# A change to a kernel

A Trainium2 kernel in raw Bass. Each change is traced through the code before it is run; then its result is given, and at the end why.

## The inputs

From the reference program:

~~~python
kernel_name = 'mk_perceiver_d1_seqx_r4_1cd5a0'
~~~

The reference program's inputs, by name, type and shape:

~~~text
x: float32 [4, 64, 256]
ctx_512: float32 [4, 1024, 128]
L0_xattn_Wq: float32 [256, 1024]
L0_xattn_Wk: float32 [128, 1024]
L0_xattn_Wv: float32 [128, 1024]
L0_xattn_Wo: float32 [1024, 256]
L0_xattn_bo: float32 [256]
L0_attn_k: float32 [2048, 256]
L0_attn_v: float32 [2048, 256]
L0_ffn_router_w: float32 [8, 256]
L0_ffn_w1: float32 [8, 256, 1024]
L0_ffn_b1: float32 [8, 1024]
L0_ffn_w2: float32 [8, 1024, 256]
L0_ffn_b2: float32 [8, 256]
~~~

## The kernel

This version passes the check below. Parts that the changes do not touch are left out, as marked.

~~~python
from contextlib import ExitStack
import concourse.bass as bass
from concourse import mybir
F32 = mybir.dt.float32
I32 = mybir.dt.int32
F16 = mybir.dt.float16
ALU = mybir.AluOpType
ACT = mybir.ActivationFunctionType
AX = mybir.AxisListType
P = 128
BANK = 512
EPS = 1e-5
PSCALE = 256.0
WSCALE = 256.0
PARTS = ((0, 0), (0, 1), (1, 0))
def perceiver_kernel(nc, x, ctx_in, wq, wk, wv, wo, bo, bank_k, bank_v, router_w, w1, b1, w2, b2, out):
    B, SEQ, D = x.shape
    KEYS, CD = ctx_in.shape[1:]
    INNER = wq.shape[1]
    HD = 64
    H = INNER // HD
    NBANK = bank_k.shape[0]
    E, _, HID = w1.shape
    CAP = int(SEQ * 2.0 / E) + 1
    TOK = B * SEQ
    NJ = TOK // P
    DC = D // P
    KC = KEYS // P
    MC = INNER // P
    NB = NBANK // P
    HC = HID // P
    TPB = H * SEQ // P
    TILES = B * TPB
    GT = 4
    GROUPS = TILES // GT
    SLOTS = 2 * CAP
    AS = NJ * SLOTS
    RING = 4
    with ExitStack() as stack:
        def sb(name, shape, dt=F32):
            return stack.enter_context(nc.sbuf_tensor(name, shape, dt))
        def sem(name):
            return stack.enter_context(nc.semaphore(name))
# ... lines 44 to 65 left out
        rwT = sb("rwT", [P, DC, E])
        b1_sb = sb("b1_sb", [E * HC, P])
        b1T = sb("b1T", [P, E * HC])
        earlier = sb("earlier", [P, SEQ])
        later = sb("later", [P, SEQ])
        slot_no = sb("slot_no", [P, NJ, AS])
        count17 = sb("count17", [P, CAP], I32)
        bn6 = sb("bn6", [P, NJ, 6])
        mv = sb("mv", [P, NJ, 2])
        vare = sb("vare", [P, NJ])
        rstd = sb("rstd", [P, NJ])
        mhalf = sb("mhalf", [P, 1])
        nmax = sb("nmax", [P, TILES])
        den = sb("den", [P, TILES])
        rden = sb("rden", [P, TILES])
        ssq = sb("ssq", [P, NJ])
        msq = sb("msq", [P, NJ])
        rnorm = sb("rnorm", [P, NJ])
        lmax = sb("lmax", [P, NJ])
        lexp = sb("lexp", [P, NJ, E])
        lsum = sb("lsum", [P, NJ])
        lrec = sb("lrec", [P, NJ])
        prob = sb("prob", [P, NJ, E])
        rank_ge = sb("rank_ge", [P, NJ, E])
        rank_gt = sb("rank_gt", [P, NJ, E])
# ... lines 91 to 97 left out
        aT = region_w[:, :].rearrange("p (m t) -> p m t", m=MC)
        rb = wk_sb[:, 0:BANK]
        def halves(region, n=None):
            return region.bitcast(F16).rearrange("p (w n) -> p w n", w=2)
        qt = halves(region_q[:, :]).rearrange("p w (b h s) -> p w b h s", b=B, h=H)
        ctx_sb = halves(region_c[:, :]).rearrange("p w (b c d) -> p w b c d", b=B, c=KC)
        ctxT = halves(region_x[:, :]).rearrange("p w (n k) -> p w n k", n=2)
        w1_split = halves(region_a[:, :]).rearrange("p w (n c h) -> p w n c h", n=2, c=DC)
        probs = region_p[:, :].rearrange("p (n k) -> p n k", n=3)
        b2_bc = region_p[0:AS, 0:E * D].rearrange("p (e d) -> p e d", e=E)
        pT = halves(region_t[:, :]).rearrange("p w (n c q) -> p w n c q", n=2, c=KC)
        act_bank = region_q[:, :].rearrange("p (j n) -> p j n", j=NJ)
        actT = region_t[:, 4096:8192].rearrange("p (j i t) -> p j i t", j=NJ, i=NB)
        k_sb = region_1[:, :].rearrange("p (i d) -> p i d", i=NB)
        kT = halves(region_k[:, :]).rearrange("p w (c n) -> p w c n", c=DC)
        squares = region_x[:, :]
        xT_split = halves(wk_sb[:, BANK:BANK + DC * TOK]).rearrange("p w (c t) -> p w c t", c=DC)
# ... lines 115 to 118 left out
        def carve(n):
            nonlocal at
            at += n
            return region_k[:, at - n:at]
        own = carve(NJ * E * SLOTS // 2).bitcast(F16).rearrange("p (j e s) -> p j e s", j=NJ, e=E)
        xgT = halves(carve(DC * E * AS)).rearrange("p w (c e s) -> p w c e s", c=DC, e=E)
# ... lines 125 to 135 left out
        ps = stack.enter_context(nc.psum_tensor("ps", [P, 2, 4 * BANK], F32))
        def bank(r, n, width=BANK):
            return ps[:, r, n * BANK:n * BANK + width]
        def score_ps(g):
            return ps[:, 0, (g % 2) * KEYS:(g % 2 + 1) * KEYS]
# ... lines 141 to 163 left out
        gather_dve = sem("gather_dve")
# ... lines 165 to 187 left out
        bank_ps = sem("bank_ps")
# ... lines 189 to 200 left out
        prob_ok = sem("prob_ok")
        spread_ps = sem("spread_ps")
        own_ok = sem("own_ok")
        gather_ps = sem("gather_ps")
        gather_act = sem("gather_act")
        hid_ps = sem("hid_ps")
        hid_in = sem("hid_in")
# ... lines 208 to 217 left out
        SETUP = 2
        extras = {TPB * b + 3: ("ctx", b + 1) for b in range(B - 1)}
        extras.update({TILES - 7 + q: ("k", q) for q in range(4)})
        STEPS = TILES + 2
# ... lines 222 to 226 left out
            if g in extras:
                pair_at[extras[g]] = pairs
                pairs += 1
        def place(h):
            m, r = divmod(h, 2)
            return 2 * (4 * (m // 4) + 2 * (m // 2 % 2) + r) + m % 2
        def even(kind, n):
            return SETUP + 2 * pair_at[kind, n]
        def odd(kind, n):
            return even(kind, n) + 1
        MISC_ORDER = [("r", 0), ("r", 1), ("r", 2), ("r", 3), ("r", 4), ("v", 0), ("v", 1), ("r", 5), ("r", 6), ("r", 7)]
        misc_no = {key: n for n, key in enumerate(MISC_ORDER)}
        block = stack.enter_context(nc.Block())
        @block.sync
        def _(sp):
            def expert(e):
                n = e % RING
                if e < RING:
                    if n == 1:
                        sp.wait_ge(turned, odd("k", 3) + 1)
                    if n == 2:
                        sp.wait_ge(pv_ps, GROUPS)
                    if n == 3:
                        sp.wait_ge(actT_ps, 4 * NJ)
                else:
                    sp.wait_ge(w1_lo, 2 * (e - RING + 1))
                sp.dma_start(w1_sb[n], w1[e].rearrange("(c p) n -> p c n", p=P)).then_inc(w1_in[n], 16)
                if e >= RING:
                    sp.wait_ge(w2_lo, e - RING + 1)
                sp.dma_start(w2_sb[n], w2[e].rearrange("(m p) d -> p m d", p=P)).then_inc(w2_in[n], 16)
            sp.dma_start(x_sb[:, :, :], x.rearrange("(j b) s d -> (b s) j d", j=NJ)).then_inc(x_in, 16)
            wq_v = wq.rearrange("(c p) n -> p c n", p=P)
            sp.dma_start(wq_sb[:, :, 0:BANK], wq_v[:, :, 0:BANK]).then_inc(wq_in[0], 16)
            sp.dma_start(wk_sb[:, :], wk).then_inc(wk_in, 16)
            ctx_v = ctx_in.rearrange("b (p c) d -> b p c d", c=KC)
            sp.dma_start(ctx_in32[:, 0], ctx_v[0]).then_inc(ctx_ld[0], 16)
            sp.dma_start(rw_sb[:, :], router_w).then_inc(rw_in, 16)
            sp.dma_start(b1_sb[:, :], b1.rearrange("e (m p) -> (e m) p", p=P)).then_inc(b1_in, 16)
            sp.dma_start(wq_sb[:, :, BANK:INNER], wq_v[:, :, BANK:INNER]).then_inc(wq_in[1], 16)
            sp.dma_start(bo_bc[:, :], bo.rearrange("(a d) -> a d", a=1).to_broadcast([P, D])).then_inc(bo_in, 16)
            sp.dma_start(ctx_in32[:, 1], ctx_v[1]).then_inc(ctx_ld[1], 16)
            sp.dma_start(wv_sb[:, :], wv).then_inc(wv_in, 16)
            sp.dma_start(wo_sb[:, :, :], wo.rearrange("(m p) d -> p m d", p=P)).then_inc(wo_in, 16)
            sp.dma_start(k_sb, bank_k.rearrange("(p i) d -> p i d", i=NB)).then_inc(k_in, 16)
            sp.dma_start(v_sb[:, :, :], bank_v.rearrange("(p i) d -> p i d", i=NB)).then_inc(v_in, 16)
            expert(0)
            for b in range(2, B):
                sp.wait_ge(ctx_lo, b - 1)
                sp.wait_ge(turned, 2 if b == 2 else odd("ctx", b - 2) + 1)
                sp.dma_start(ctx_in32[:, b % 2], ctx_v[b]).then_inc(ctx_ld[b], 16)
            expert(1)
            sp.wait_ge(turned, odd("p", TILES - 1) + 1)
            sp.dma_start(b2_bc, b2.rearrange("(a e) d -> a e d", a=1).to_broadcast([AS, E, D])).then_inc(b2_in, 16)
            expert(2)
            for e in range(RING - 1, E):
                expert(e)
            out_v = out.rearrange("(j b) s d -> j (b s) d", j=NJ)
            for j in range(NJ):
                sp.wait_ge(fin_ok, j + 1)
                sp.dma_start(out_v[j], fin[:, j]).then_inc(out_done, 16)
            sp.wait_ge(out_done, 16 * NJ)
        @block.gpsimd
        def _(pool):
            steps = 0
            def link(ins):
                nonlocal steps
                steps += 1
                ins.then_inc(pool_step, 1)
                pool.wait_ge(pool_step, steps)
            def power():
                pool.tensor_tensor(rstd[:, lo:hi], vare[:, lo:hi], mhalf[:, 0:1].to_broadcast([P, hi - lo]),
                                   ALU.pow).then_inc(rstd_ok, 1)
            link(pool.memset(mhalf[:, :], -0.5))
            link(pool.memset(ident[:, :], 0.0))
            pool.affine_select(out=ident[:, :], in_=ident[:, :], compare_op=ALU.not_equal, fill=1.0,
                               base=0, pattern=[[-1, P]], channel_multiplier=1).then_inc(consts, 1)
            lo, hi = 0, NJ
            pool.wait_ge(var_ok, 1)
            power()
            def context_lo(b):
                pool.wait_ge(ctx_hi, b + 1)
                pool.tensor_tensor(ctx_sb[:, 1, b], ctx_in32[:, b % 2], ctx_sb[:, 0, b], ALU.subtract).then_inc(ctx_lo, 1)
            def second_lo(e):
                pool.wait_ge(w2_hi, e + 1)
                pool.tensor_tensor(w2_split[e % 3][:, 1], w2_sb[e % RING], w2_split[e % 3][:, 0],
                                   ALU.subtract).then_inc(w2_lo, 1)
            context_lo(0)
            pool.wait_ge(bo_in, 16)
            pool.wait_ge(x_in, 16)
            for j in range(NJ):
                pool.tensor_tensor(x1[:, j], x_sb[:, j], bo_bc[:, :], ALU.add).then_inc(resid, 1)
            for m, sign in ((earlier, 1), (later, -1)):
                link(pool.memset(m[:, :], 1.0))
                for n in range(P // SEQ):
                    rows = m[n * SEQ:(n + 1) * SEQ, :]
                    link(pool.affine_select(out=rows, in_=rows, compare_op=ALU.is_gt, fill=0.0,
                                            base=0, pattern=[[-sign, SEQ]], channel_multiplier=sign))
            link(pool.iota(count17[:, :], pattern=[[1, CAP]], base=0, channel_multiplier=0))
            link(pool.memset(slot_no[:, :, :], -1.0))
            for j in range(NJ):
                for n in range(2):
                    at_ = j * SLOTS + n * CAP
                    link(pool.tensor_copy(slot_no[64 * n:64 * n + 64, j, at_:at_ + CAP], count17[64 * n:64 * n + 64, :]))
            pool.sem_inc(consts, 1)
            for b in range(1, B):
                context_lo(b)
            n = 1
            for j, kind in ((0, "ln"), (0, "bank"), (1, "ln"), (0, "ln"), (1, "bank"), (1, "ln")):
                lo, hi = j, j + 1
                n += 1
                if kind == "ln":
                    pool.wait_ge(var_ok, n)
                    power()
                else:
                    pool.wait_ge(var_ok, n)
                    pool.tensor_tensor(rnorm[:, lo:hi], msq[:, lo:hi], mhalf[:, 0:1], ALU.pow).then_inc(rstd_ok, 1)
                    if j == NJ - 1:
                        second_lo(0)
                        second_lo(1)
            for e in range(2, E):
                second_lo(e)
        @block.tensor
        def _(pe):
            def free_unit(u):
                if u >= 2:
                    pe.wait_ge(turn_dve, u - 1)
            def turn(u, blocks):
                free_unit(u)
                for dst, src, idn in blocks:
                    mm = pe.transpose(dst, src, idn)
                mm.then_inc(turned, 1)
            def turn_pair(u, sources):
                for half in range(2):
                    turn(u + half, [(bank(1, half)[:, n * P:(n + 1) * P], src, ident[:, :])
                                    for n, src in enumerate(sources[half])])
            def turn_ctx(b, u):
                pe.wait_ge(ctx_ld[b], 16)
                turn_pair(u, [[ctx_in32[:, b % 2, c] for c in range(4 * half, 4 * half + 4)] for half in range(2)])
# ... lines 365 to 372 left out
            for m in range(MC):
                mm = pe.transpose(bank(1, 2 + m // 4)[:, (m % 4) * P:(m % 4 + 1) * P], wk_sb[:, m * P:(m + 1) * P], ident[:, :])
                if m % 4 == 3:
                    mm.then_inc(wkT_ps, 1)
            def queries(m, dst):
                for mm_ in (m, m + 1):
                    for c in range(DC):
                        mm = pe.matmul(dst[:, (mm_ % 2) * TOK:(mm_ % 2 + 1) * TOK], wq_sb[:, c, mm_ * P:(mm_ + 1) * P],
                                       xT[:, c, :], start=(c == 0), stop=(c == DC - 1))
                mm.then_inc(q_ps, 1)
            def query_keys(m, dsts):
                for mm_ in (m, m + 1):
                    for r in range(2):
                        mm = pe.matmul(dsts[r].rearrange("p (b q s) -> p b q s", b=B, q=2)[:, :, mm_ % 2, :],
                                       wkT[64 * r:64 * r + 64, mm_, :], qhT[64 * r:64 * r + 64, mm_, :],
                                       start=True, stop=True)
                        if mm_ % 2:
                            mm.then_inc(qk_ps, 1)
# ... lines 391 to 400 left out
            def scores(g):
                b, t = divmod(g, TPB)
                if t == 0:
                    pe.wait_ge(turn_dve, 2 if b == 0 else odd("ctx", b) + 1)
                if g < TPB:
                    pe.wait_ge(qk_lo, max(g + 1, 4 if g < 2 else 0))
                if g >= 2:
                    pe.wait_ge(exped, g - 1)
# ... lines 409 to 414 left out
            def turn_probs(g):
                pe.wait_ge(exped, g + 1)
                turn_pair(even("p", g), [[probs[:, g % 3, c * P:(c + 1) * P] for c in range(4 * half, 4 * half + 4)]
                                         for half in range(2)])
            def spread_recip(k):
                pe.wait_ge(recip, k + 1)
                n = misc_no["r", k]
                if n:
                    pe.wait_ge(misc_act, n)
                else:
                    pe.wait_ge(small_ok, 1)
                if k == 5:
                    pe.wait_ge(x1_ok, 1)
                if k == 6:
                    pe.wait_ge(x1T_ok, 1)
                for q in range(GT):
                    g = GT * k + q
                    mm = pe.transpose(bank(1, MISC)[:, q * P:(q + 1) * P], rden[:, g:g + 1].to_broadcast([P, P]), ident[:, :])
                mm.then_inc(misc_ps, 1)
            def attend(k, c):
                b = k * GT // TPB
                if c == 0:
                    pe.wait_ge(turn_dve, odd("p", GT * k + GT - 1) + 1)
                    pe.wait_ge(ctx_lo, b + 1)
                    if k:
                        pe.wait_ge(attended, k)
                for cw, pw in PARTS:
                    mm = pe.matmul(bank(1, PV), ctx_sb[:, cw, b, c], pT[:, pw, k % 2, c, :],
                                   start=(c == 0 and cw + pw == 0), stop=(c == KC - 1 and cw == 1))
                if c == KC - 1:
                    mm.then_inc(pv_ps, 1)
            def values(j, half):
                if j == 0 and half == 0:
                    pe.wait_ge(wv_in, 16)
                if half == 0:
                    pe.wait_ge(attended, 4 * j + 4)
                if j == 0:
                    dst = bank(1, MISC)
                    pe.wait_ge(misc_act, misc_no["v", half])
                else:
                    dst = bank(1, half)
                    if half == 0:
                        pe.wait_ge(turn_dve, odd("p", TILES - 1) + 1)
                for m in range(4 * half, 4 * half + 4):
                    for r in range(2):
                        h = 2 * m + r
                        mm = pe.matmul(dst[64 * r:64 * r + 64, (m % 4) * P:(m % 4 + 1) * P], wv_sb[:, h * HD:(h + 1) * HD],
                                       oT[:, place(h), j * P:(j + 1) * P], start=True, stop=True)
                mm.then_inc(misc_ps if j == 0 else vp_ps, 1)
            def project(j):
                pe.wait_ge(wo_in, 16)
                if j == 0:
                    pe.wait_ge(misc_act, misc_no["v", 1] + 1)
                else:
                    pe.wait_ge(vp_out, 2)
                    pe.wait_ge(misc_act, len(MISC_ORDER))
                for m in range(MC):
                    mm = pe.matmul(bank(1, MISC)[:, 0:D], aT[:, m, :], wo_sb[:, m, :], start=(m == 0), stop=(m == MC - 1))
                mm.then_inc(wo_ps, 1)
            def turn_x1(j):
                pe.wait_ge(normed, NJ + j + 1)
                dst = bank(1, MISC)
                if j:
                    pe.wait_ge(x1_ok, 2)
                for c in range(DC):
                    mm = pe.transpose(dst[:, c * P:(c + 1) * P], xn[:, j, c * P:(c + 1) * P], ident[:, :])
                mm.then_inc(x1T_ps, 1)
            def bank_scores(j):
                pe.wait_ge(x1T_ok, j + 1)
                if j == 0:
                    pe.wait_ge(turn_dve, odd("k", 3) + 1)
                    pe.wait_ge(exped, TILES)
                else:
                    pe.wait_ge(attended, GROUPS)
                    pe.wait_ge(vp_out, 2)
                for c in range(DC):
                    for xw, kw in PARTS:
                        for n in range(4):
                            mm = pe.matmul(bank(j, n), xT_split[:, xw, c, j * P:(j + 1) * P],
                                           kT[:, kw, c, n * BANK:(n + 1) * BANK],
                                           start=(c == 0 and xw + kw == 0), stop=(c == DC - 1 and xw == 1))
                mm.then_inc(bank_ps, 1)
            def turn_bank(j):
                pe.wait_ge(gelued, j + 1)
                for u in range(4):
                    for n in range(4):
                        i = 4 * u + n
                        mm = pe.transpose(bank(j, u)[:, n * P:(n + 1) * P], act_bank[:, j, i * P:(i + 1) * P], ident[:, :])
                    mm.then_inc(actT_ps, 1)
            def bank_values(j, half):
                pe.wait_ge(v_in, 16)
                pe.wait_ge(actT_act, 2 * j + 2)
                pe.wait_ge(actT_dve, 2 * j + 2)
                for i in range(half * NB // 2, (half + 1) * NB // 2):
                    mm = pe.matmul(bank(j, 0)[:, 0:D], actT[:, j, i, :], v_sb[:, i, :], start=(i == 0), stop=(i == NB - 1))
                if half:
                    mm.then_inc(bank_out, 1)
            def turn_x2(j):
                pe.wait_ge(normed, 2 * NJ + j + 1)
                for c in range(DC):
                    mm = pe.transpose(bank(j, 1)[:, c * P:(c + 1) * P], xn[:, j, c * P:(c + 1) * P], ident[:, :])
                mm.then_inc(x2T_ps, 1)
            def router(j):
                pe.wait_ge(x2T_ok, j + 1)
                for c in range(DC):
                    mm = pe.matmul(bank(j, 1)[:, D:D + E], xT[:, c, j * P:(j + 1) * P], rwT[:, c, :],
                                   start=(c == 0), stop=(c == DC - 1))
                mm.then_inc(logit_ps, 1)
            def spread_prob(j):
                pe.wait_ge(prob_ok, j + 1)
                for e in range(E):
                    dst = bank(j, 2 + e // 4)[:, (e % 4) * P:(e % 4 + 1) * P]
                    pe.transpose(dst, prob[:, j, e:e + 1].to_broadcast([P, P]), ident[:, :])
                    mm = pe.transpose(dst[0:SEQ, SEQ:P], prob[0:SEQ, j, e:e + 1].to_broadcast([SEQ, SEQ]), ident[0:SEQ, 0:SEQ])
                    if e % 4 == 3:
                        mm.then_inc(spread_ps, 1)
            def gather(j):
                pe.wait_ge(own_ok, j + 1)
                pe.wait_ge(xn_lo, j + 1)
                for c in range(DC):
                    for w in range(2):
                        mm = pe.matmul(bank(j, 2 * c + w)[:, 0:E * SLOTS], xn_split[:, w, j, c * P:(c + 1) * P], own[:, j],
                                       start=True, stop=True)
                        mm.then_inc(gather_ps, 1)
            def expert_up(e):
                pe.wait_ge(w1_lo, 2 * (e + 1))
                if e == 0:
                    pe.wait_ge(gather_act, NJ * DC)
                    pe.wait_ge(gather_dve, NJ * DC)
                if e >= 2:
                    pe.wait_ge(hid_in, 2 * (e - 1))
                for m in range(HC):
                    for c in range(DC):
                        for ww, xw in PARTS:
                            mm = pe.matmul(bank(0, 2 * (e % 2) + m // 4)[:, (m % 4) * AS:(m % 4 + 1) * AS],
                                           w1_split[:, ww, e % 2, c, m * P:(m + 1) * P], xgT[:, xw, c, e, :],
                                           start=(c == 0 and ww + xw == 0), stop=(c == DC - 1 and ww == 1))
                    if m % 4 == 3:
                        mm.then_inc(hid_ps, 1)
            def turn_gated(e):
                pe.wait_ge(gated_ok, e + 1)
                if e:
                    pe.wait_ge(gatedT_ok, e)
                for j in range(NJ):
                    mm = pe.transpose(bank(1, 0)[0:AS, j * P:(j + 1) * P], gated[:, e % 2, j, :], ident[:, :])
                mm.then_inc(gatedT_ps, 1)
            def expert_down(e):
                pe.wait_ge(w2_lo, e + 1)
                pe.wait_ge(hid_split, 2 * (e + 1))
                if e:
                    pe.wait_ge(y_ok, e)
                for ww, hw in PARTS:
                    for m in range(HC):
                        mm = pe.matmul(bank(1, 1)[0:AS, 0:D], h_split[:, hw, e % 2, m, :], w2_split[e % 3][:, ww, m, :],
                                       start=(m == 0 and ww + hw == 0), stop=(m == HC - 1 and ww == 1))
                mm.then_inc(y_ps, 1)
            def mix(e):
                pe.wait_ge(y_ok, e + 1)
                pe.wait_ge(gatedT_ok, e + 1)
                for j in range(NJ):
                    mm = pe.matmul(bank(1, 2 + j)[:, 0:D], gatedT[:, e % 2, j * P:(j + 1) * P], y_sb[:, e % 2, :],
                                   start=(e == 0), stop=(e == E - 1))
                mm.then_inc(mixed, 1)
            for g in range(STEPS):
# ... lines 579 to 611 left out
                if g == 29:
                    pe.wait_ge(misc_act, misc_no["r", 5] + 1)
                    turn_x1(0)
                if g in extras:
                    kind, n = extras[g]
                    if kind == "ctx":
                        if n >= 2:
                            pe.wait_ge(scored, TPB * (n - 1))
                        turn_ctx(n, even("ctx", n))
                    else:
                        pe.wait_ge(k_in, 16)
                        turn_pair(even("k", n), [[k_sb[:, 4 * n + q, c * P:(c + 1) * P] for q in range(4)]
                                                 for c in range(DC)])
            bank_scores(0)
            spread_recip(GROUPS - 1)
            for c in range(KC):
                attend(GROUPS - 1, c)
            turn_bank(0)
            values(1, 0)
            values(1, 1)
            project(1)
            bank_values(0, 0)
            bank_values(0, 1)
            turn_x1(1)
            bank_scores(1)
            turn_x2(0)
            router(0)
            turn_bank(1)
            spread_prob(0)
            bank_values(1, 0)
            bank_values(1, 1)
            gather(0)
            turn_x2(1)
            router(1)
            spread_prob(1)
            gather(1)
            expert_up(0)
            turn_gated(0)
            for e in range(E):
                if e + 1 < E:
                    expert_up(e + 1)
                if e:
                    mix(e - 1)
                if e + 1 < E:
                    turn_gated(e + 1)
                expert_down(e)
            mix(E - 1)
        @block.scalar
        def _(act):
            def copy_turned(u, dst, scale=None):
                act.wait_ge(turned, u + 1)
                if scale:
                    act.mul(dst, bank(1, u % 2), scale).then_inc(turn_act, 1)
                else:
                    act.copy(dst, bank(1, u % 2)).then_inc(turn_act, 1)
            def context_hi(b):
                act.wait_ge(ctx_ld[b], 16)
                act.copy(ctx_sb[:, 0, b], ctx_in32[:, b % 2]).then_inc(ctx_hi, 1)
            qk_banks = [bank(0, 2), bank(0, 3), bank(0, 0), bank(0, 1)] + 2 * [bank(1, PV), bank(1, MISC)]
            def qk_hi_part(n):
                act.wait_ge(qk_ps, n + 1)
                act.mul(qt[:, 0, :, 2 * n:2 * n + 2, :], qk_banks[n].rearrange("p (b q s) -> p b q s", b=B, q=2),
                        HD ** -0.5).then_inc(qk_hi, 1)
# ... lines 675 to 680 left out
            for half in range(2):
                copy_turned(half, ctxT[:, 0, 0, half * BANK:(half + 1) * BANK])
            for n in range(4):
                qk_hi_part(n)
            context_hi(0)
            def misc_copy(key, dst):
                act.wait_ge(misc_ps, misc_no[key] + 1)
                if key[0] == "r":
                    act.mul(dst, bank(1, MISC), 1.0 / PSCALE).then_inc(misc_act, 1)
                else:
                    act.copy(dst, bank(1, MISC)).then_inc(misc_act, 1)
            def x1_turned(j):
                act.wait_ge(x1T_ps, j + 1)
                act.copy(xT_split[:, 0, :, j * P:(j + 1) * P], bank(1, MISC, D)).then_inc(x1T_hi, 1)
            def recip_copy(k):
                if k:
                    act.wait_ge(attended, k)
                misc_copy(("r", k), rb)
# ... lines 699 to 733 left out
            def bank_norm(j):
                act.wait_ge(bank_ps, j + 1)
                act.activation(squares, ps[:, j, :], ACT.Square, accum_out=ssq[:, j:j + 1]).then_inc(squared, 1)
            def bank_gelu(j):
                act.wait_ge(squared, j + 1)
                act.wait_ge(rstd_ok, (3, 6)[j])
                act.activation(act_bank[:, j, :], ps[:, j, :], ACT.Gelu, scale=rnorm[:, j:j + 1]).then_inc(gelued, 1)
            def bank_turned(j):
                for u in range(2):
                    act.wait_ge(actT_ps, 4 * j + u + 1)
                    act.copy(actT[:, j, 4 * u:4 * u + 4, :], bank(j, u)).then_inc(actT_act, 1)
            def x2_turned(j):
                act.wait_ge(x2T_ps, j + 1)
                act.copy(xT[:, :, j * P:(j + 1) * P], bank(j, 1, D)).then_inc(x2T_ok, 1)
            def tokens_hi(j):
                act.wait_ge(normed, 2 * NJ + j + 1)
                act.copy(xn_split[:, 0, j, :], xn[:, j, :]).then_inc(xn_hi, 1)
            def router_exp(j):
                act.wait_ge(lmax_ok, j + 1)
                act.activation(lexp[:, j, :], bank(j, 1)[:, D:D + E], ACT.Exp, bias=lmax[:, j:j + 1],
                               accum_out=lsum[:, j:j + 1]).then_inc(lexp_ok, 1)
            def gathered(j):
                for c in range(DC):
                    act.wait_ge(gather_ps, 2 * (DC * j + c) + 1)
                    act.copy(xgT[:, 0, c, :, j * SLOTS:(j + 1) * SLOTS],
                             bank(j, 2 * c)[:, 0:E * SLOTS].rearrange("p (e s) -> p e s", e=E)).then_inc(gather_act, 1)
            def first_hi(e):
                act.wait_ge(w1_in[e % RING], 16 * (e // RING + 1))
                if e >= 2:
                    act.wait_ge(hid_ps, 2 * (e - 1))
                else:
                    act.wait_ge(vp_ps, 2)
                for c in range(DC):
                    act.mul(w1_split[:, 0, e % 2, c], w1_sb[e % RING][:, c], WSCALE).then_inc(w1_hi, 1)
            def second_hi(e):
                act.wait_ge(w2_in[e % RING], 16 * (e // RING + 1))
                if e == 0:
                    act.wait_ge(turned, odd("ctx", B - 1) + 1)
                    act.wait_ge(ctx_lo, B)
                elif e == 1:
                    act.wait_ge(wo_ps, NJ)
                elif e == 2:
                    act.wait_ge(own_ok, NJ)
                else:
                    act.wait_ge(y_ps, e - 2)
                act.copy(w2_split[e % 3][:, 0], w2_sb[e % RING]).then_inc(w2_hi, 1)
            bank_norm(0)
            recip_copy(GROUPS - 1)
            bank_gelu(0)
            bank_turned(0)
            for half in range(2):
                act.wait_ge(vp_ps, half + 1)
                act.copy(aT[:, 4 * half:4 * half + 4, :], bank(1, half)).then_inc(vp_out, 1)
            first_hi(0)
            first_hi(1)
            x1_turned(1)
            second_hi(0)
            second_hi(1)
            x2_turned(0)
            bank_norm(1)
            bank_gelu(1)
            bank_turned(1)
            router_exp(0)
            tokens_hi(0)
            gathered(0)
            x2_turned(1)
            tokens_hi(1)
            router_exp(1)
            act.wait_ge(prob_ok, 1)
            act.activation(lexp[:, 0, 0:1], mhalf[:, 0:1], ACT.Gelu)
            gathered(1)
            for e in range(E):
                act.wait_ge(gatedT_ps, e + 1)
                if e >= 2:
                    act.wait_ge(mixed, e - 1)
                act.copy(gatedT[:, e % 2, :], bank(1, 0)[0:AS, 0:TOK]).then_inc(gatedT_ok, 1)
                for half in range(2):
                    act.wait_ge(hid_in, 2 * e + half + 1)
                    if e >= 2:
                        act.wait_ge(hid_split, 2 * (e - 2) + half + 1)
                    act.activation(h_act[:, e % 2, 4 * half:4 * half + 4, :], h_in[:, e % 2, 4 * half:4 * half + 4, :],
                                   ACT.Gelu).then_inc(hid_ok, 1)
                if e + 2 < E:
                    first_hi(e + 2)
                    second_hi(e + 2)
        @block.vector
        def _(dve):
            steps = 0
            def link(ins):
                nonlocal steps
                steps += 1
                ins.then_inc(dve_step, 1)
                dve.wait_ge(dve_step, steps)
            def lo_part(dst, hi, src, scale=None):
                if scale:
                    return dve.scalar_tensor_tensor(out=dst, in0=src, scalar=scale, in1=hi, op0=ALU.mult,
                                                    op1=ALU.subtract)
                return dve.tensor_tensor(dst, src, hi, ALU.subtract)
            def lo_turned(u, split, scale=None):
                dve.wait_ge(turn_act, u + 1)
                lo_part(split(1), split(0), bank(1, u % 2), scale).then_inc(turn_dve, 1)
            variances = 0
            def variance(src, js):
                nonlocal variances
                for j in js:
                    link(dve.bn_stats(bn6[:, j, :], src[:, j, :]))
                for j in js:
                    link(dve.bn_aggr(mv[:, j, :], bn6[:, j, :]))
                variances += 1
                dve.tensor_scalar(vare[:, js[0]:js[-1] + 1], mv[:, js[0]:js[-1] + 1, 1], EPS, None,
                                  ALU.add).then_inc(var_ok, 1)
                return variances
            def normalise(src, js, n):
                dve.wait_ge(rstd_ok, n)
                for j in js:
                    dve.tensor_scalar(xn[:, j, :], src[:, j, :], mv[:, j, 0:1], rstd[:, j:j + 1], ALU.subtract,
                                      ALU.mult).then_inc(normed, 1)
# ... lines 851 to 853 left out
            def qk_lo_part(n):
                dve.wait_ge(qk_hi, n + 1)
                lo_part(qt[:, 1, :, 2 * n:2 * n + 2, :].rearrange("p b q s -> p b (q s)"),
                        qt[:, 0, :, 2 * n:2 * n + 2, :].rearrange("p b q s -> p b (q s)"),
                        qk_banks[n].rearrange("p (b t) -> p b t", b=B), HD ** -0.5).then_inc(qk_lo, 1)
# ... lines 859 to 866 left out
            def scale_attended(k):
                dve.wait_ge(pv_ps, k + 1)
                dve.wait_ge(misc_act, misc_no["r", k] + 1)
                b, tq = divmod(k, 2)
                dve.tensor_tensor(oT[:, 8 * tq:8 * tq + 8, b * SEQ:(b + 1) * SEQ],
                                  bank(1, PV).rearrange("p (h s) -> p h s", s=SEQ),
                                  rb[:, :].rearrange("p (h s) -> p h s", s=SEQ), ALU.mult).then_inc(attended, 1)
            def x1_lo(j):
                dve.wait_ge(x1T_hi, j + 1)
                lo_part(xT_split[:, 1, :, j * P:(j + 1) * P], xT_split[:, 0, :, j * P:(j + 1) * P],
                        bank(1, MISC, D).rearrange("p (c t) -> p c t", c=DC)).then_inc(x1T_ok, 1)
            def first_lo(e):
                for c in range(DC):
                    dve.wait_ge(w1_hi, DC * e + c + 1)
                    lo_part(w1_split[:, 1, e % 2, c], w1_split[:, 0, e % 2, c], w1_sb[e % RING][:, c],
                            WSCALE).then_inc(w1_lo, 1)
            def gathered(j):
                for c in range(DC):
                    dve.wait_ge(gather_ps, 2 * (DC * j + c) + 2)
                    dve.tensor_copy(xgT[:, 1, c, :, j * SLOTS:(j + 1) * SLOTS],
                                    bank(j, 2 * c + 1)[:, 0:E * SLOTS].rearrange("p (e s) -> p e s",
                                                                                 e=E)).then_inc(gather_dve, 1)
            def tokens_lo(j):
                dve.wait_ge(xn_hi, j + 1)
                lo_part(xn_split[:, 1, j, :], xn_split[:, 0, j, :], xn[:, j, :]).then_inc(xn_lo, 1)
            def residual1(j):
                dve.wait_ge(wo_ps, j + 1)
                dve.wait_ge(resid, NJ)
                dve.tensor_tensor(x1[:, j, :], bank(1, MISC)[:, 0:D], x1[:, j, :], ALU.add).then_inc(x1_ok, 1)
                dve.wait_ge(x1_ok, j + 1)
            def mean_square(j):
                nonlocal variances
                dve.wait_ge(squared, j + 1)
                variances += 1
                dve.tensor_scalar(msq[:, j:j + 1], ssq[:, j:j + 1], 1.0 / NBANK, None, ALU.mult).then_inc(var_ok, 1)
            def bank_turned(j):
                for u in range(2, 4):
                    dve.wait_ge(actT_ps, 4 * j + u + 1)
                    dve.tensor_copy(actT[:, j, 4 * u:4 * u + 4, :], bank(j, u)).then_inc(actT_dve, 1)
            def residual2(j):
                dve.wait_ge(bank_out, j + 1)
                dve.tensor_tensor(x2[:, j, :], bank(j, 0)[:, 0:D], x1[:, j, :], ALU.add).then_inc(x2_ok, 1)
                dve.wait_ge(x2_ok, j + 1)
            def router_max(j):
                dve.wait_ge(logit_ps, j + 1)
                dve.tensor_reduce(lmax[:, j:j + 1], bank(j, 1)[:, D:D + E], AX.X, ALU.max, negate=True).then_inc(lmax_ok, 1)
            def router_prob(j):
                dve.wait_ge(lexp_ok, j + 1)
                link(dve.reciprocal(lrec[:, j:j + 1], lsum[:, j:j + 1]))
                dve.tensor_scalar(prob[:, j, :], lexp[:, j, :], lrec[:, j:j + 1], None, ALU.mult).then_inc(prob_ok, 1)
            def ranks(j):
                for e in range(E):
                    if e % 4 == 0:
                        dve.wait_ge(spread_ps, 2 * j + e // 4 + 1)
                    src = bank(j, 2 + e // 4)[:, (e % 4) * P + SEQ:(e % 4 + 1) * P]
                    dve.scalar_tensor_tensor(out=compared[:, 0, e, :], in0=src, scalar=prob[:, j, e:e + 1], in1=earlier[:, :],
                                             op0=ALU.is_ge, op1=ALU.mult, accum_out=rank_ge[:, j, e:e + 1])
                    last = dve.scalar_tensor_tensor(out=compared[:, 1, e, :], in0=src, scalar=prob[:, j, e:e + 1],
                                                    in1=later[:, :], op0=ALU.is_gt, op1=ALU.mult,
                                                    accum_out=rank_gt[:, j, e:e + 1])
                link(last)
                link(dve.tensor_tensor(rank[:, j, :], rank_ge[:, j, :], rank_gt[:, j, :], ALU.add))
                dve.tensor_tensor(own[:, j], slot_no[:, j:j + 1, j * SLOTS:(j + 1) * SLOTS].to_broadcast([P, E, SLOTS]),
                                  rank[:, j, :].rearrange("p (e a) -> p e a", a=1).to_broadcast([P, E, SLOTS]),
                                  ALU.is_equal).then_inc(own_ok, 1)
            for g in range(STEPS):
                if g >= 10 and (g - 10) % GT == 0:
                    scale_attended((g - 10) // GT)
                if g < TILES:
# ... lines 936 to 947 left out
                if g >= 2:
                    q = g - 2
                    if q % GT == 0 and q // GT >= 2:
                        dve.wait_ge(pv_ps, q // GT - 1)
                    for half in range(2):
                        lo_turned(even("p", q) + half, lambda w: pT[:, w, q // GT % 2, 4 * half:4 * half + 4,
                                                                   (q % GT) * P:(q % GT + 1) * P], PSCALE)
                if g >= 5 and (g - 5) % GT == 0:
                    k = (g - 5) // GT
                    dve.wait_ge(exped, GT * k + GT)
                    dve.reciprocal(rden[:, GT * k:GT * k + GT], den[:, GT * k:GT * k + GT]).then_inc(recip, 1)
                if g in extras:
                    kind, n = extras[g]
                    for half in range(2):
                        if kind == "ctx":
                            lo_turned(even("ctx", n) + half, lambda w: ctxT[:, w, n % 2, half * BANK:(half + 1) * BANK])
                        else:
                            lo_turned(even("k", n) + half, lambda w: kT[:, w, half, n * BANK:(n + 1) * BANK])
                if g == 25:
                    residual1(0)
                    ln2 = variance(x1, [0])
                if g == 26:
                    normalise(x1, [0], ln2)
                if g == 29:
                    x1_lo(0)
            scale_attended(GROUPS - 2) if (STEPS - 1 - 10) // GT < GROUPS - 2 else None
            mean_square(0)
            scale_attended(GROUPS - 1)
            bank_turned(0)
            residual1(1)
            normalise(x1, [1], variance(x1, [1]))
            x1_lo(1)
            residual2(0)
            normalise(x2, [0], variance(x2, [0]))
            first_lo(0)
            first_lo(1)
            mean_square(1)
            router_max(0)
            bank_turned(1)
            router_prob(0)
            tokens_lo(0)
            ranks(0)
            residual2(1)
            normalise(x2, [1], variance(x2, [1]))
            gathered(0)
            router_max(1)
            router_prob(1)
            tokens_lo(1)
            ranks(1)
            gathered(1)
            def gate(e):
                if e >= 2:
                    dve.wait_ge(gatedT_ps, e - 1)
                for j in range(NJ):
                    last = dve.tensor_scalar(gated[:, e % 2, j, :], slot_no[:, j, :], rank[:, j, e:e + 1],
                                             prob[:, j, e:e + 1], ALU.is_equal, ALU.mult)
                last.then_inc(gated_ok, 1)
            def add_b1(e):
                for half in range(2):
                    dve.wait_ge(hid_ps, 2 * e + half + 1)
                    if e >= 2:
                        dve.wait_ge(hid_ok, 2 * (e - 2) + half + 1)
                    at_ = e * HC + 4 * half
                    dve.scalar_tensor_tensor(
                        out=h_in[:, e % 2, 4 * half:4 * half + 4, :],
                        in0=bank(0, 2 * (e % 2) + half)[:, 0:4 * AS].rearrange("p (m s) -> p m s", m=4),
                        scalar=1.0 / WSCALE, op0=ALU.mult, op1=ALU.add,
                        in1=b1T[:, at_:at_ + 4].rearrange("p (m a) -> p m a", a=1).to_broadcast([P, 4, AS]),
                    ).then_inc(hid_in, 1)
            def split_hidden(e):
                if e >= 2:
                    dve.wait_ge(y_ps, e - 1)
                for half in range(2):
                    dve.wait_ge(hid_ok, 2 * e + half + 1)
                    part = slice(4 * half, 4 * half + 4)
                    link(dve.tensor_copy(h_split[:, 0, e % 2, part, :], h_act[:, e % 2, part, :]))
                    lo_part(h_split[:, 1, e % 2, part, :], h_split[:, 0, e % 2, part, :],
                            h_act[:, e % 2, part, :]).then_inc(hid_split, 1)
# ... lines 1026 to 1029 left out
            for e in range(E):
# ... lines 1031 to 1038 left out
                if e >= 2:
                    dve.wait_ge(mixed, e - 1)
                dve.tensor_tensor(y_sb[:, e % 2, :], bank(1, 1)[0:AS, 0:D], b2_bc[:, e, :], ALU.add).then_inc(y_ok, 1)
            dve.wait_ge(mixed, E)
            for j in range(NJ):
                dve.tensor_tensor(fin[:, j, :], bank(1, 2 + j)[:, 0:D], x2[:, j, :], ALU.add).then_inc(fin_ok, 1)
_INS = ['x', 'ctx_512', 'L0_xattn_Wq', 'L0_xattn_Wk', 'L0_xattn_Wv', 'L0_xattn_Wo', 'L0_xattn_bo', 'L0_attn_k',
        'L0_attn_v', 'L0_ffn_router_w', 'L0_ffn_w1', 'L0_ffn_b1', 'L0_ffn_w2', 'L0_ffn_b2']
_OUTS = [((4, 64, 256), 'float32')]
def kernel(**inputs):
# ... lines 1049 to 1054 left out
    for name in _INS:
        a = _np.ascontiguousarray(inputs[name])
        arrays[f"in_{name}_dram"] = a
        args.append(nc.dram_tensor(f"in_{name}_dram", a.shape, _mybir.dt.from_np(a.dtype), kind="ExternalInput").ap())
    for i, (shape, dtype) in enumerate(_OUTS):
        dt = _mybir.dt.from_np(_np.dtype(dtype))
        args.append(nc.dram_tensor(f"out_{i}_dram", shape, dt, kind="ExternalOutput").ap())
# ... lines 1062 to 1066 left out
~~~

## The check

Each version is built for the chip and then run in the instruction-level simulator with its race detector on. The run must end, and the outputs must be finite and agree with the reference within bounds. A version can fail by a data race, a semaphore race, a deadlock, NaN or inf, wrong values, a read of memory that it has not written, or a refusal by the build. The simulator fills memory that was never written with NaN and refuses most reads of bytes that still belong to an earlier tile. The race detector takes semaphore waits and drains, with what follows from them, as order. Queue order serves between TensorE's matmuls and transposes, except in the row-tile case below; on another engine it does not order a compute instruction's write after an earlier compute instruction's read, whatever the distance. It also counts as data races, when nothing orders them, two engines on one PSUM bank and 32-partition quadrant, reads included; two matmuls from different row tiles of one tiling mode into one bank and quadrant; and two Pool instructions in which different Q7 cores both read or both write the same 16 partitions, the cores being counted from each operand's start partition. A wait on an engine's compute instruction covers its earlier compute instructions. Most reads of SBUF or PSUM bytes last written under another tensor's name are refused, padding included.

## Change 1, to the kernel above

~~~diff
--- before.py
+++ after.py
@@ -75,6 +75,7 @@
         vare = sb("vare", [P, NJ])
         rstd = sb("rstd", [P, NJ])
         mhalf = sb("mhalf", [P, 1])
+        unread = sb("unread", [P, 1])
         nmax = sb("nmax", [P, TILES])
         den = sb("den", [P, TILES])
         rden = sb("rden", [P, TILES])
@@ -236,6 +237,10 @@
             return even(kind, n) + 1
         MISC_ORDER = [("r", 0), ("r", 1), ("r", 2), ("r", 3), ("r", 4), ("v", 0), ("v", 1), ("r", 5), ("r", 6), ("r", 7)]
         misc_no = {key: n for n, key in enumerate(MISC_ORDER)}
+        SPREAD_LAST = [E - 7, E - 4, E - 1]
+        def spread_place(e):
+            n = sum(e > last for last in SPREAD_LAST)
+            return n + 1, e - (SPREAD_LAST[n - 1] + 1 if n else 0)
         block = stack.enter_context(nc.Block())
         @block.sync
         def _(sp):
@@ -337,12 +342,11 @@
                 if kind == "ln":
                     pool.wait_ge(var_ok, n)
                     power()
+                    if n in (4, 5):
+                        second_lo(n - 4)
                 else:
                     pool.wait_ge(var_ok, n)
                     pool.tensor_tensor(rnorm[:, lo:hi], msq[:, lo:hi], mhalf[:, 0:1], ALU.pow).then_inc(rstd_ok, 1)
-                    if j == NJ - 1:
-                        second_lo(0)
-                        second_lo(1)
             for e in range(2, E):
                 second_lo(e)
         @block.tensor
@@ -479,7 +483,7 @@
                 for c in range(DC):
                     mm = pe.transpose(dst[:, c * P:(c + 1) * P], xn[:, j, c * P:(c + 1) * P], ident[:, :])
                 mm.then_inc(x1T_ps, 1)
-            def bank_scores(j):
+            def bank_scores(j, c, parts):
                 pe.wait_ge(x1T_ok, j + 1)
                 if j == 0:
                     pe.wait_ge(turn_dve, odd("k", 3) + 1)
@@ -487,13 +491,13 @@
                 else:
                     pe.wait_ge(attended, GROUPS)
                     pe.wait_ge(vp_out, 2)
-                for c in range(DC):
-                    for xw, kw in PARTS:
-                        for n in range(4):
-                            mm = pe.matmul(bank(j, n), xT_split[:, xw, c, j * P:(j + 1) * P],
-                                           kT[:, kw, c, n * BANK:(n + 1) * BANK],
-                                           start=(c == 0 and xw + kw == 0), stop=(c == DC - 1 and xw == 1))
-                mm.then_inc(bank_ps, 1)
+                for xw, kw in parts:
+                    for n in range(4):
+                        mm = pe.matmul(bank(j, n), xT_split[:, xw, c, j * P:(j + 1) * P],
+                                       kT[:, kw, c, n * BANK:(n + 1) * BANK],
+                                       start=(c == 0 and xw + kw == 0), stop=(c == DC - 1 and xw == 1))
+                if c == DC - 1 and parts[-1] == PARTS[-1]:
+                    mm.then_inc(bank_ps, 1)
             def turn_bank(j):
                 pe.wait_ge(gelued, j + 1)
                 for u in range(4):
@@ -523,10 +527,11 @@
             def spread_prob(j):
                 pe.wait_ge(prob_ok, j + 1)
                 for e in range(E):
-                    dst = bank(j, 2 + e // 4)[:, (e % 4) * P:(e % 4 + 1) * P]
+                    n, at_ = spread_place(e)
+                    dst = bank(j, n)[:, at_ * P:(at_ + 1) * P]
                     pe.transpose(dst, prob[:, j, e:e + 1].to_broadcast([P, P]), ident[:, :])
                     mm = pe.transpose(dst[0:SEQ, SEQ:P], prob[0:SEQ, j, e:e + 1].to_broadcast([SEQ, SEQ]), ident[0:SEQ, 0:SEQ])
-                    if e % 4 == 3:
+                    if e in SPREAD_LAST:
                         mm.then_inc(spread_ps, 1)
             def gather(j):
                 pe.wait_ge(own_ok, j + 1)
@@ -536,20 +541,22 @@
                         mm = pe.matmul(bank(j, 2 * c + w)[:, 0:E * SLOTS], xn_split[:, w, j, c * P:(c + 1) * P], own[:, j],
                                        start=True, stop=True)
                         mm.then_inc(gather_ps, 1)
-            def expert_up(e):
+            def expert_up(e, slots):
                 pe.wait_ge(w1_lo, 2 * (e + 1))
-                if e == 0:
-                    pe.wait_ge(gather_act, NJ * DC)
-                    pe.wait_ge(gather_dve, NJ * DC)
+                if e < 2:
+                    tiles = (slots.stop + SLOTS - 1) // SLOTS
+                    pe.wait_ge(gather_act, tiles * DC)
+                    pe.wait_ge(gather_dve, tiles * DC)
                 if e >= 2:
                     pe.wait_ge(hid_in, 2 * (e - 1))
                 for m in range(HC):
+                    hid = bank(0, 2 * (e % 2) + m // 4)
                     for c in range(DC):
                         for ww, xw in PARTS:
-                            mm = pe.matmul(bank(0, 2 * (e % 2) + m // 4)[:, (m % 4) * AS:(m % 4 + 1) * AS],
-                                           w1_split[:, ww, e % 2, c, m * P:(m + 1) * P], xgT[:, xw, c, e, :],
+                            mm = pe.matmul(hid[:, (m % 4) * AS + slots.start:(m % 4) * AS + slots.stop],
+                                           w1_split[:, ww, e % 2, c, m * P:(m + 1) * P], xgT[:, xw, c, e, slots],
                                            start=(c == 0 and ww + xw == 0), stop=(c == DC - 1 and ww == 1))
-                    if m % 4 == 3:
+                    if m % 4 == 3 and slots.stop == AS:
                         mm.then_inc(hid_ps, 1)
             def turn_gated(e):
                 pe.wait_ge(gated_ok, e + 1)
@@ -622,7 +629,8 @@
                         pe.wait_ge(k_in, 16)
                         turn_pair(even("k", n), [[k_sb[:, 4 * n + q, c * P:(c + 1) * P] for q in range(4)]
                                                  for c in range(DC)])
-            bank_scores(0)
+            for c in range(DC):
+                bank_scores(0, c, PARTS)
             spread_recip(GROUPS - 1)
             for c in range(KC):
                 attend(GROUPS - 1, c)
@@ -631,25 +639,29 @@
             values(1, 1)
             project(1)
             bank_values(0, 0)
+            turn_x1(1)
             bank_values(0, 1)
-            turn_x1(1)
-            bank_scores(1)
+            bank_scores(1, 0, PARTS)
             turn_x2(0)
+            bank_scores(1, 1, PARTS[:1])
             router(0)
+            bank_scores(1, 1, PARTS[1:])
+            spread_prob(0)
             turn_bank(1)
-            spread_prob(0)
+            gather(0)
             bank_values(1, 0)
             bank_values(1, 1)
-            gather(0)
+            expert_up(0, slice(0, SLOTS))
             turn_x2(1)
             router(1)
+            expert_up(1, slice(0, SLOTS))
             spread_prob(1)
             gather(1)
-            expert_up(0)
+            expert_up(0, slice(SLOTS, AS))
             turn_gated(0)
             for e in range(E):
                 if e + 1 < E:
-                    expert_up(e + 1)
+                    expert_up(e + 1, slice(SLOTS if e == 0 else 0, AS))
                 if e:
                     mix(e - 1)
                 if e + 1 < E:
@@ -765,6 +777,8 @@
                     act.wait_ge(vp_ps, 2)
                 for c in range(DC):
                     act.mul(w1_split[:, 0, e % 2, c], w1_sb[e % RING][:, c], WSCALE).then_inc(w1_hi, 1)
+            def load_table(function):
+                act.activation(unread[:, :], mhalf[:, :], function)
             def second_hi(e):
                 act.wait_ge(w2_in[e % RING], 16 * (e // RING + 1))
                 if e == 0:
@@ -786,21 +800,23 @@
                 act.copy(aT[:, 4 * half:4 * half + 4, :], bank(1, half)).then_inc(vp_out, 1)
             first_hi(0)
             first_hi(1)
-            x1_turned(1)
             second_hi(0)
             second_hi(1)
+            x1_turned(1)
+            load_table(ACT.Exp)
             x2_turned(0)
+            router_exp(0)
+            load_table(ACT.Gelu)
+            tokens_hi(0)
             bank_norm(1)
             bank_gelu(1)
             bank_turned(1)
-            router_exp(0)
-            tokens_hi(0)
+            load_table(ACT.Exp)
             gathered(0)
             x2_turned(1)
             tokens_hi(1)
             router_exp(1)
-            act.wait_ge(prob_ok, 1)
-            act.activation(lexp[:, 0, 0:1], mhalf[:, 0:1], ACT.Gelu)
+            load_table(ACT.Gelu)
             gathered(1)
             for e in range(E):
                 act.wait_ge(gatedT_ps, e + 1)
@@ -916,9 +932,9 @@
                 dve.tensor_scalar(prob[:, j, :], lexp[:, j, :], lrec[:, j:j + 1], None, ALU.mult).then_inc(prob_ok, 1)
             def ranks(j):
                 for e in range(E):
-                    if e % 4 == 0:
-                        dve.wait_ge(spread_ps, 2 * j + e // 4 + 1)
-                    src = bank(j, 2 + e // 4)[:, (e % 4) * P + SEQ:(e % 4 + 1) * P]
+                    dve.wait_ge(spread_ps, len(SPREAD_LAST) * j + spread_place(e)[0])
+                    n, at_ = spread_place(e)
+                    src = bank(j, n)[:, at_ * P + SEQ:(at_ + 1) * P]
                     dve.scalar_tensor_tensor(out=compared[:, 0, e, :], in0=src, scalar=prob[:, j, e:e + 1], in1=earlier[:, :],
                                              op0=ALU.is_ge, op1=ALU.mult, accum_out=rank_ge[:, j, e:e + 1])
                     last = dve.scalar_tensor_tensor(out=compared[:, 1, e, :], in0=src, scalar=prob[:, j, e:e + 1],
@@ -974,22 +990,22 @@
             mean_square(0)
             scale_attended(GROUPS - 1)
             bank_turned(0)
+            first_lo(0)
             residual1(1)
             normalise(x1, [1], variance(x1, [1]))
+            first_lo(1)
             x1_lo(1)
             residual2(0)
             normalise(x2, [0], variance(x2, [0]))
-            first_lo(0)
-            first_lo(1)
-            mean_square(1)
             router_max(0)
-            bank_turned(1)
             router_prob(0)
             tokens_lo(0)
+            mean_square(1)
             ranks(0)
+            bank_turned(1)
+            gathered(0)
             residual2(1)
             normalise(x2, [1], variance(x2, [1]))
-            gathered(0)
             router_max(1)
             router_prob(1)
             tokens_lo(1)
~~~

### Trace

1. Hunks in order.
- New SBUF tile `unread` [P,1].
- `SPREAD_LAST`, `spread_place`: bank and column for each expert's spread block.
- Pool: `second_lo(0/1)` move from the (1,"bank") trip to the "ln" trips n = 4, 5.
- PE `bank_scores` split by `c` and `parts`; `bank_ps` raised on the last part only.
- PE `spread_prob` writes banks 1..3 of row j; `spread_ps` gains 3 per j.
- PE `expert_up` takes `slots`; the waits on `gather_act`/`gather_dve` follow `slots`; `hid_ps` is raised only when `slots.stop == AS`.
- PE tail order changed.
- ACT: `load_table` writes `unread` from `mhalf`; tail reordered; the `prob_ok` wait and the dummy Gelu into `lexp` removed.
- DVE `ranks` follows `spread_place`; DVE tail reordered.

2. Sizes. The output is (4,64,256): B=4, SEQ=64, D=256, NJ=2, DC=2. `CAP` = int(128/E)+1 with the name `count17` gives E=8, CAP=17, SLOTS=34, AS=68. `hid_ps` at 2 per expert gives HC=8.

3. `spread_place`: SPREAD_LAST=[1,4,7]. e=0,1 give bank 1, at 0,1; e=2,3,4 give bank 2, at 0..2; e=5,6,7 give bank 3, at 0..2. `ranks` waits `3*j + n`: for j=0 the values are 1, 2, 3, for j=1 they are 4, 5, 6. Each value is reached at the last transpose into that bank, so DVE reads one bank while PE writes another. Counts match.

4. Bank (j,1) is a new target of the spread. Do earlier readers finish first? It holds the x2 transposes (columns 0:256) and the logits (256:264). `spread_prob` waits `prob_ok` j+1, which follows `lexp_ok`, raised by `router_exp(j)`. That ACT instruction comes after `x2_turned(j)` and waits `lmax_ok`, so it covers DVE `router_max`. All three readers are ordered before the transposes. `gather(j)` overwrites banks 0..3 after `own_ok`, which follows `link(last)` in `ranks`.

5. Split accumulation in `bank_scores(1, …)`. The groups sit in row 1, banks 0..3. Interleaved are `turn_x2(0)` and `router(0)` into bank (0,1), a different bank, so no written-bits of row 1 are cleared. `start` holds only at c=0, part (0,0). `bank_scores(1,1,PARTS[:1])` has `parts[-1]`=(0,0) and raises nothing; `PARTS[1:]` ends in (1,0) and raises `bank_ps` to 2. `turn_x1(1)` writes bank (1,MISC) before the group, and `x1T_ok` ≥ 2 covers both of its readers.

6. Split `expert_up`. Each m runs its own start…stop group to the end before the next m starts. The Trainium skill, "PSUM — Partial Sum Buffer", states that a first matmul clears bits and leaves data. Columns m·68+0:34 survive when m·68+34:68 is started later. `hid_ps` is raised only in the second halves, in order e=0 (1,2) then e=1 (3,4), as `add_b1` expects. `expert_up(0, 0:34)` writes banks (0,0), (0,1) and `expert_up(1, 0:34)` writes (0,2), (0,3); tiles=1 gives waits of 2 on both gather semaphores, covering every evacuation of `gather(0)`. Nothing else writes row 0 before the second halves, as `turn_x2(1)`, `router(1)`, `spread_prob(1)` and `gather(1)` use row 1.

7. Pool counts. n = 2..7 over (0,ln),(0,bank),(1,ln),(0,ln),(1,bank),(1,ln). DVE raises `var_ok`: x1[0] 2, `mean_square(0)` 3, x1[1] 4, x2[0] 5, `mean_square(1)` 6, x2[1] 7. The new DVE order keeps this sequence, so `rstd_ok` (3, 6) still names `rnorm`.

8. Is there a wait cycle? Pool at n=4 raises `rstd_ok` 4, then blocks on `w2_hi` 1. ACT `second_hi(0)` needs `w2_in`, `turned` and `ctx_lo` 4, all earlier. `second_hi(1)` needs `wo_ps` 2 from `project(1)`, which needs `vp_out` 2, issued before it on ACT. ACT then reaches `x1_turned(1)`. PE `turn_x1(1)` needs `normed` 4, which needs DVE `first_lo(0)` (`w1_hi` from `first_hi(0)`, earlier on ACT), `residual1(1)` and `rstd_ok` 4. `first_lo(1)` needs `first_hi(1)`, which needs `w1_in[1]` and `vp_ps` 2. All resolve.

9. Later part. `turn_x2(0)` needs `normed` 5: `residual2(0)` after `bank_out` 1 from `bank_values(0,1)`, issued earlier on PE. ACT `router_exp(0)` needs `router(0)`; DVE `tokens_lo(0)` needs `tokens_hi(0)`; `mean_square(1)` needs `bank_norm(1)`, which needs `bank_ps` 2, raised before `spread_prob(0)`. `bank_gelu(1)` needs `rstd_ok` 6, with Pool past `second_lo(1)`. `turn_bank(1)` precedes `gather(0)`, and `ranks(0)` needs only `spread_prob(0)`. `bank_values(1,0)` needs ACT and DVE `bank_turned(1)`, both ahead of `gathered(0)`. No cycle.

10. `normed` order stays 3, 4, 5, 6 for x1[0], x1[1], x2[0], x2[1]. `normalise(x2,[0])` rewrites `xn[:,0]` long after `turn_x1(0)`, which `bank_out` 1 covers.

11. Aliased SBUF. `xgT` and `own` are carved from `region_k`, which holds `kT`, read by `bank_scores(1)`. `own[:,0]` is written at the end of `ranks(0)`, after the `spread_ps` waits, and `spread_prob(0)` follows the last `bank_scores` part on PE. `xgT` is written after `gather_ps`. `tokens_hi(0)` now runs on ACT before `bank_norm(1)`. It writes `xn_split[:,0,0]` after `router_exp(0)`, which is ordered only after `router(0)`; `bank_scores(1,1,PARTS[1:])` is issued after that and reads `kT`. Before the change the `bank_ps` 2 wait in `bank_norm(1)` preceded `tokens_hi(0)`. DVE `tokens_lo(0)` has likewise moved ahead of `mean_square(1)` and `bank_turned(1)`. The definitions of `xn_split`, `compared`, `rank` and `w2_split` are left out, so whether these bytes overlap `kT` cannot be read.

12. `xT` is written by `x2_turned(0)` after `x2T_ps` 1, while `bank_scores(1,1,…)` still reads `xT_split` in `wk_sb`. The printed definition places `xT_split` in `wk_sb`; that of `xT` is left out. `squares` (`region_x`) is written by `bank_norm(1)` after `second_hi(0/1)` as before. `second_lo(0/1)` now precede `rstd_ok` 5 and 6 rather than follow them; `bank_gelu(1)` covers both.

13. `load_table`. The operands are SBUF fp32 [P,1], legal on ScalarE. `mhalf` was written by Pool with `link`, covered through `rstd_ok` 3 in `bank_gelu(0)`. `unread` is new and never read, but four ACT instructions write it, none carries `then_inc`, so order between them rests on waits covering an earlier ACT instruction.
- First (Exp) to second (Gelu): between them stand `x2_turned(0)` and `router_exp(0)`. The latter waits `lmax_ok` 1, from `router_max(0)`, from `logit_ps` 1, from `router(0)`, which waited `x2T_ok` 1. `x2_turned(0)` is later on ACT than the first write and so covers it.
- Second to third: `bank_gelu(1)` waits `squared` 2, raised by `bank_norm(1)`, later than the second write.
- Third to fourth: `router_exp(1)` through `x2T_ok` 2 from `x2_turned(1)` closes it the same way.

14. The removed `prob_ok` wait guarded only the dummy write into `lexp`, which is gone. `lexp[:,1]` is a separate slice from `lexp[:,0]`.

15. Bank pairs. ACT `gathered(0)` reads (0,0), (0,2) and DVE reads (0,1), (0,3), each after its own `gather_ps` value. `gather(0)` writing (0,0) follows `residual2(0)` through `own_ok`. `residual2(1)` reads (1,0) while PE writes row 0, and `turn_x2(1)` waits `normed` 6. `router(1)` into (1,1) waits `x2T_ok` 2.

16. Weighing. The printed lines show matching counts, no cycle and no bank collision. The riskiest printed accesses are the spread into bank (j,1), closed by `pe.wait_ge(prob_ok, j + 1)`, and the half-filled expert banks, closed by the waits of 2 on `gather_act` and `gather_dve`. The open point is the earlier `xn_split` write of step 11, whose placement is left out; an overlap with `kT` would be a data race. On the printed lines the forecast is a pass.

Verdict before the run: it passes the check (chance of passing: 57 in 100).

### Result

The version passed the check.

## Why change 1 passed

A near version failed with a data race:

~~~text
PsumBankConflict: PSUM bank conflict (core 0): DVE READ(ps) and the earlier PE WRITE(ps) both use PSUM bank 2, partitions 0-31, and nothing orders them: the earlier instruction is PE instruction #926 and engine DVE is only synchronized with PE instructions through #923.
Prior Instruction I-1366 :  PE Matmult out=[dt.float32@ps_set+1408:[[4096, 128], [1, 128]]] in=[dt.float32@ident_set:[[128, 128], [1, 128]], dt.float32@prob_set+3:[[16, 128], [0, 128]]] start_tensor_calc=True stop_tensor_calc=True is_transpose=True tile_size=(128, 128) tile_position=(0, 0) 
[cut]
~~~

From that version to this one:

~~~diff
--- before.py
+++ after.py
@@ -238,4 +238,8 @@
         MISC_ORDER = [("r", 0), ("r", 1), ("r", 2), ("r", 3), ("r", 4), ("v", 0), ("v", 1), ("r", 5), ("r", 6), ("r", 7)]
         misc_no = {key: n for n, key in enumerate(MISC_ORDER)}
+        SPREAD_LAST = [E - 7, E - 4, E - 1]
+        def spread_place(e):
+            n = sum(e > last for last in SPREAD_LAST)
+            return n + 1, e - (SPREAD_LAST[n - 1] + 1 if n else 0)
         block = stack.enter_context(nc.Block())
         @block.sync
@@ -524,8 +528,9 @@
                 pe.wait_ge(prob_ok, j + 1)
                 for e in range(E):
-                    dst = bank(j, 2 + e // 4)[:, (e % 4) * P:(e % 4 + 1) * P]
+                    n, at_ = spread_place(e)
+                    dst = bank(j, n)[:, at_ * P:(at_ + 1) * P]
                     pe.transpose(dst, prob[:, j, e:e + 1].to_broadcast([P, P]), ident[:, :])
                     mm = pe.transpose(dst[0:SEQ, SEQ:P], prob[0:SEQ, j, e:e + 1].to_broadcast([SEQ, SEQ]), ident[0:SEQ, 0:SEQ])
-                    if e % 2:
+                    if e in SPREAD_LAST:
                         mm.then_inc(spread_ps, 1)
             def gather(j):
@@ -928,7 +933,7 @@
             def ranks(j):
                 for e in range(E):
-                    if e % 2 == 0:
-                        dve.wait_ge(spread_ps, (E * j + e) // 2 + 1)
-                    src = bank(j, 2 + e // 4)[:, (e % 4) * P + SEQ:(e % 4 + 1) * P]
+                    dve.wait_ge(spread_ps, len(SPREAD_LAST) * j + spread_place(e)[0])
+                    n, at_ = spread_place(e)
+                    src = bank(j, n)[:, at_ * P + SEQ:(at_ + 1) * P]
                     dve.scalar_tensor_tensor(out=compared[:, 0, e, :], in0=src, scalar=prob[:, j, e:e + 1], in1=earlier[:, :],
                                              op0=ALU.is_ge, op1=ALU.mult, accum_out=rank_ge[:, j, e:e + 1])
~~~

The rule: two engines may not use one PSUM bank and 32-partition quadrant unordered, even at disjoint columns. The check states it, and the Trainium skill, "PSUM — Partial Sum Buffer", says such a pair raises a collision on trn2.

The exposed place is `spread_prob` against `ranks`. The near version kept `bank(j, 2 + e // 4)` but signalled at `if e % 2:`. For j=0, `spread_ps` reached 1 after e=1, releasing DVE onto bank 2 while PE still had e=2 and e=3 to transpose into it. The message fits: `prob_set+3` is j=0, e=3, and `ps_set+1408` is 2·512 + 3·128, bank 2, column 384. At two transposes per expert, #923 is likely the second transpose of e=1 and #926 the first of e=3. The DVE read is likely that of e=0 or e=1.

The original kernel shared those banks safely because `e % 4 == 3` signalled only a finished bank. The passing version keeps that property: `spread_place` puts experts 0–1, 2–4 and 5–7 in banks 1, 2 and 3, `if e in SPREAD_LAST` signals at e=1, 4, 7, and `dve.wait_ge(spread_ps, len(SPREAD_LAST) * j + spread_place(e)[0])` waits 1–3, then 4–6. The newly used bank (j,1) is freed of its earlier readers by `pe.wait_ge(prob_ok, j + 1)`. A chip run: not run.

The trace in hindsight. Step 3 decided it: each `spread_ps` value arrives at the last transpose into its bank, the property the near version lacked. Step 4 closed the reuse of bank (j,1). Step 16 ranked that reuse and the half-filled expert banks as riskiest rather than the signal placement of step 3.

Step 2 inferred E=8 from the name `count17`; the partition step of 16 on `prob_set` (NJ·E) confirms it. HC=8 was inferred from the `hid_ps` counts. Steps 11 and 12 rested on left-out definitions of `xn_split`, `xT`, `compared`, `rank` and `w2_split`. The pass settles that the race detector found no unordered overlap there with `kT` or `xT_split`; it settles nothing about the chip.

To carry over. When a change signals PSUM results earlier so that a reader can start sooner, check that each increment sits on the last TensorE write into the bank and quadrant the reader will open or on a later TensorE matmul or transpose, or that TensorE waits for the reader before it writes there again, since disjoint columns do not separate them. For a bank newly taken into use, trace its earlier readers to a wait that precedes the first write.
